# Static unrolling of the group loop on all five engines, with constant DRAM indices for group loads and stores

A Trainium2 kernel in raw Bass, reviewed for correctness before it was run.

## The reference

~~~python
import numpy as np
import jax
import jax.numpy as jnp
def _softmax(x, axis=-1):
    return jax.nn.softmax(x, axis=axis)
def _gelu(x):
    return jax.nn.gelu(x, approximate=True)
def _silu(x):
    return jax.nn.silu(x)
def _sigmoid(x):
    return jax.nn.sigmoid(x)
def _layernorm(x, axis=-1, eps=1e-05):
    m = jnp.mean(x, axis=axis, keepdims=True)
    v = jnp.var(x, axis=axis, keepdims=True)
    return (x - m) / jnp.sqrt(v + eps)
def _scatter_add(tgt, idx, src, axis=0):
    return tgt.at[idx].add(src)
def _segment_sum(src, seg, n):
    return jax.ops.segment_sum(src, seg, n)
kernel_name = 'mk_decoder_preln_d1_seqx_r8_fc74ea'
def setup_inputs(seed: int=0):
    np.random.seed(seed)
    _w = jnp.asarray
    def _rec_inputs():
        import jax
        import jax.numpy as jnp
        _rk = jax.random.key(seed)
        x = 7.22e-05 + 1 * jax.random.normal(jax.random.fold_in(_rk, 1), (128, 64, 128), jnp.float32)
        _lenS = 64 - jax.random.randint(jax.random.fold_in(_rk, 7), (128,), 0, max(1, 64 // 4) + 1, jnp.int32)
        _lenS2 = 64 - jax.random.randint(jax.random.fold_in(_rk, 8), (128,), 0, max(1, 64 // 4) + 1, jnp.int32)
        _ctx_1024P = jax.random.normal(jax.random.fold_in(_rk, 11), (128, 16, 128), jnp.float32)
        _ctx_1024c = jax.random.dirichlet(jax.random.fold_in(_rk, 511), 0.3 * jnp.ones((16,), jnp.float32), (128, 64))
        _ctx_1024t = jnp.einsum('bsk,bkd->bsd', _ctx_1024c, _ctx_1024P)
        _ctx_1024t = _ctx_1024t * jax.lax.rsqrt(jnp.mean(jnp.square(_ctx_1024t)) + 1e-12) * 0.953939
        ctx_1024 = 4.13588e-05 + 0.999923 * (_ctx_1024t + 0.3 * jax.random.normal(jax.random.fold_in(_rk, 611), (128, 64, 128), jnp.float32))
        return (x, ctx_1024)
    x, ctx_1024 = _rec_inputs()
    def _L0_attn_setup():
        import jax, jax.numpy as jnp
        import numpy as np
        DIM = 128
        NUM_HEADS = 16
        DIM_HEAD = 64
        POOL = 8
        SCALE = DIM_HEAD ** (-0.5)
        key = jax.random.key(seed)
        k1, k2, k3, k4 = jax.random.split(key, 4)
        inner = NUM_HEADS * DIM_HEAD
        x = jax.random.normal(k1, (4, 512, DIM), dtype=jnp.float32)
        Wqkv = jax.random.normal(k2, (DIM, 3 * inner), dtype=jnp.float32) * DIM ** (-0.5)
        Wo = jax.random.normal(k3, (inner, DIM), dtype=jnp.float32) * inner ** (-0.5)
        bo = jax.random.normal(k4, (DIM,), dtype=jnp.float32) * 0.01
        return {'x': x, 'Wqkv': Wqkv, 'Wo': Wo, 'bo': bo}
    _L0_attn_all = _L0_attn_setup()
    _L0_attn_in = {k: v for k, v in _L0_attn_all.items() if k in ('Wqkv', 'Wo', 'bo')}
    del _L0_attn_all
    def _L0_xattn_setup():
        import jax, jax.numpy as jnp
        import numpy as np
        N_HEADS = 16
        D_MODEL = 128
        D_K = D_MODEL // N_HEADS
        NEG_INF = -1000000000.0
        def _split_heads(x):
            B, S, _ = x.shape
            return x.reshape(B, S, N_HEADS, D_K).transpose(0, 2, 1, 3)
        key = jax.random.key(seed)
        ks = jax.random.split(key, 7)
        B, S, D = (4, 256, D_MODEL)
        scale = 1.0 / np.sqrt(D)
        return {'query': jax.random.normal(ks[0], (B, S, D), dtype=jnp.float32), 'key': jax.random.normal(ks[1], (B, S, D), dtype=jnp.float32), 'value': jax.random.normal(ks[2], (B, S, D), dtype=jnp.float32), 'Wq': jax.random.normal(ks[3], (D, D), dtype=jnp.float32) * scale, 'Wk': jax.random.normal(ks[4], (D, D), dtype=jnp.float32) * scale, 'Wv': jax.random.normal(ks[5], (D, D), dtype=jnp.float32) * scale, 'Wo': jax.random.normal(ks[6], (D, D), dtype=jnp.float32) * scale}
    _L0_xattn_all = _L0_xattn_setup()
    _L0_xattn_in = {k: v for k, v in _L0_xattn_all.items() if k in ('Wq', 'Wk', 'Wv', 'Wo')}
    del _L0_xattn_all
    def _L0_ffn_setup():
        import jax, jax.numpy as jnp
        import numpy as np
        DIM = 128
        E = 16
        TOPK = 2
        G = 4
        TOPK_G = 2
        INTER = 64
        N_SHARED = 2
        ROUTE_SCALE = 1.0
        def _gate(xf, gate_w, gate_b):
            scores = xf @ gate_w.T
            scores = jax.nn.softmax(scores.astype(jnp.float32), axis=-1)
            orig = scores
            scores = scores + gate_b
            T = xf.shape[0]
            sg = scores.reshape(T, G, E // G)
            group_scores = jax.lax.top_k(sg, 2)[0].sum(-1)
            _, gidx = jax.lax.top_k(group_scores, TOPK_G)
            keep = jax.nn.one_hot(gidx, G).sum(axis=1) > 0
            sg = jnp.where(keep[:, :, None], sg, -jnp.inf)
            scores = sg.reshape(T, E)
            _, idx = jax.lax.top_k(scores, TOPK)
            weights = jnp.take_along_axis(orig, idx, axis=1)
            weights = (weights * ROUTE_SCALE).astype(xf.dtype)
            return (weights, idx)
        key = jax.random.key(seed)
        ks = jax.random.split(key, 16)
        s = lambda fan_in: 1.0 / np.sqrt(fan_in)
        inp = {'x': jax.random.normal(ks[0], (4, 128, DIM), dtype=jnp.float32), 'gate_w': jax.random.normal(ks[1], (E, DIM), dtype=jnp.float32) * s(DIM), 'gate_b': jnp.zeros((E,), dtype=jnp.float32), 'We1': jax.random.normal(ks[2], (E, DIM, INTER), dtype=jnp.float32) * s(DIM), 'be1': jnp.zeros((E, INTER), dtype=jnp.float32), 'We2': jax.random.normal(ks[3], (E, INTER, DIM), dtype=jnp.float32) * s(INTER), 'be2': jnp.zeros((E, DIM), dtype=jnp.float32), 'We3': jax.random.normal(ks[4], (E, DIM, INTER), dtype=jnp.float32) * s(DIM), 'be3': jnp.zeros((E, INTER), dtype=jnp.float32), 'ws1': jax.random.normal(ks[5], (DIM, N_SHARED * INTER), dtype=jnp.float32) * s(DIM), 'bs1': jnp.zeros((N_SHARED * INTER,), dtype=jnp.float32), 'ws2': jax.random.normal(ks[6], (N_SHARED * INTER, DIM), dtype=jnp.float32) * s(N_SHARED * INTER), 'bs2': jnp.zeros((DIM,), dtype=jnp.float32), 'ws3': jax.random.normal(ks[7], (DIM, N_SHARED * INTER), dtype=jnp.float32) * s(DIM), 'bs3': jnp.zeros((N_SHARED * INTER,), dtype=jnp.float32)}
        return inp
    _L0_ffn_all = _L0_ffn_setup()
    _L0_ffn_in = {k: v for k, v in _L0_ffn_all.items() if k in ('gate_w', 'gate_b', 'We1', 'be1', 'We2', 'be2', 'We3', 'be3', 'ws1', 'bs1', 'ws2', 'bs2', 'ws3', 'bs3')}
    del _L0_ffn_all
    return {'x': x, 'ctx_1024': ctx_1024, 'L0_attn_Wqkv': _L0_attn_in['Wqkv'], 'L0_attn_Wo': _L0_attn_in['Wo'], 'L0_attn_bo': _L0_attn_in['bo'], 'L0_xattn_Wq': _L0_xattn_in['Wq'], 'L0_xattn_Wk': _L0_xattn_in['Wk'], 'L0_xattn_Wv': _L0_xattn_in['Wv'], 'L0_xattn_Wo': _L0_xattn_in['Wo'], 'L0_ffn_gate_w': _L0_ffn_in['gate_w'], 'L0_ffn_gate_b': _L0_ffn_in['gate_b'], 'L0_ffn_We1': _L0_ffn_in['We1'], 'L0_ffn_be1': _L0_ffn_in['be1'], 'L0_ffn_We2': _L0_ffn_in['We2'], 'L0_ffn_be2': _L0_ffn_in['be2'], 'L0_ffn_We3': _L0_ffn_in['We3'], 'L0_ffn_be3': _L0_ffn_in['be3'], 'L0_ffn_ws1': _L0_ffn_in['ws1'], 'L0_ffn_bs1': _L0_ffn_in['bs1'], 'L0_ffn_ws2': _L0_ffn_in['ws2'], 'L0_ffn_bs2': _L0_ffn_in['bs2'], 'L0_ffn_ws3': _L0_ffn_in['ws3'], 'L0_ffn_bs3': _L0_ffn_in['bs3']}
def reference(x, ctx_1024, L0_attn_Wqkv, L0_attn_Wo, L0_attn_bo, L0_xattn_Wq, L0_xattn_Wk, L0_xattn_Wv, L0_xattn_Wo, L0_ffn_gate_w, L0_ffn_gate_b, L0_ffn_We1, L0_ffn_be1, L0_ffn_We2, L0_ffn_be2, L0_ffn_We3, L0_ffn_be3, L0_ffn_ws1, L0_ffn_bs1, L0_ffn_ws2, L0_ffn_bs2, L0_ffn_ws3, L0_ffn_bs3):
    import jax
    import jax.numpy as jnp
    def _L0_attn_ref(x, Wqkv, Wo, bo):
        import jax, jax.numpy as jnp
        import numpy as np
        DIM = 128
        NUM_HEADS = 16
        DIM_HEAD = 64
        POOL = 8
        SCALE = DIM_HEAD ** (-0.5)
        b, t, _ = x.shape
        h, d = (NUM_HEADS, DIM_HEAD)
        qkv = x @ Wqkv
        qkv = qkv.reshape(b, t, 3, h, d)
        qkv = jnp.transpose(qkv, (2, 0, 3, 1, 4))
        q, k, v = (qkv[0], qkv[1], qkv[2])
        agent = q.reshape(b, h, POOL, t // POOL, d).mean(axis=3)
        s1 = jnp.einsum('bhid,bhjd->bhij', agent * SCALE, k)
        p1 = jax.nn.softmax(s1, axis=-1)
        v_agent = jnp.einsum('bhij,bhjd->bhid', p1, v)
        s2 = jnp.einsum('bhid,bhjd->bhij', q * SCALE, agent)
        p2 = jax.nn.softmax(s2, axis=-1)
        out = jnp.einsum('bhij,bhjd->bhid', p2, v_agent)
        out = jnp.transpose(out, (0, 2, 1, 3)).reshape(b, t, h * d)
        return out @ Wo + bo
    def _L0_xattn_ref(query, key, value, Wq, Wk, Wv, Wo):
        import jax, jax.numpy as jnp
        import numpy as np
        N_HEADS = 16
        D_MODEL = 128
        D_K = D_MODEL // N_HEADS
        NEG_INF = -1000000000.0
        def _split_heads(x):
            B, S, _ = x.shape
            return x.reshape(B, S, N_HEADS, D_K).transpose(0, 2, 1, 3)
        B, S, D = query.shape
        Q = _split_heads(query @ Wq.T)
        K = _split_heads(key @ Wk.T)
        V = _split_heads(value @ Wv.T)
        scores = jnp.einsum('bhqd,bhkd->bhqk', Q, K) / jnp.sqrt(jnp.float32(D_K))
        causal = jnp.where(jnp.tril(jnp.ones((S, S), dtype=bool)), 0.0, NEG_INF).astype(scores.dtype)
        scores = scores + causal[None, None, :, :]
        attn = jax.nn.softmax(scores, axis=-1)
        heads = jnp.einsum('bhqk,bhkd->bhqd', attn, V)
        concat = heads.transpose(0, 2, 1, 3).reshape(B, S, D)
        out = concat @ Wo.T
        return out
    def _L0_ffn_ref(x, gate_w, gate_b, We1, be1, We2, be2, We3, be3, ws1, bs1, ws2, bs2, ws3, bs3):
        import jax, jax.numpy as jnp
        import numpy as np
        DIM = 128
        E = 16
        TOPK = 2
        G = 4
        TOPK_G = 2
        INTER = 64
        N_SHARED = 2
        ROUTE_SCALE = 1.0
        def _gate(xf, gate_w, gate_b):
            scores = xf @ gate_w.T
            scores = jax.nn.softmax(scores.astype(jnp.float32), axis=-1)
            orig = scores
            scores = scores + gate_b
            T = xf.shape[0]
            sg = scores.reshape(T, G, E // G)
            group_scores = jax.lax.top_k(sg, 2)[0].sum(-1)
            _, gidx = jax.lax.top_k(group_scores, TOPK_G)
            keep = jax.nn.one_hot(gidx, G).sum(axis=1) > 0
            sg = jnp.where(keep[:, :, None], sg, -jnp.inf)
            scores = sg.reshape(T, E)
            _, idx = jax.lax.top_k(scores, TOPK)
            weights = jnp.take_along_axis(orig, idx, axis=1)
            weights = (weights * ROUTE_SCALE).astype(xf.dtype)
            return (weights, idx)
        shape = x.shape
        xf = x.reshape(-1, DIM)
        weights, idx = _gate(xf, gate_w, gate_b)
        combine = (jax.nn.one_hot(idx, E, dtype=xf.dtype) * weights[..., None]).sum(1)
        h1 = jnp.einsum('td,edi->tei', xf, We1) + be1
        h3 = jnp.einsum('td,edi->tei', xf, We3) + be3
        h = jax.nn.silu(h1) * h3
        yo = jnp.einsum('tei,eid->ted', h, We2) + be2
        y = jnp.einsum('te,ted->td', combine, yo)
        z = jax.nn.silu(xf @ ws1 + bs1) * (xf @ ws3 + bs3) @ ws2 + bs2
        return (y + z).reshape(shape)
    x = x + _L0_attn_ref(_layernorm(x, axis=-1), L0_attn_Wqkv, L0_attn_Wo, L0_attn_bo)
    x = x + _L0_xattn_ref(_layernorm(x, axis=-1), ctx_1024, ctx_1024, L0_xattn_Wq, L0_xattn_Wk, L0_xattn_Wv, L0_xattn_Wo)
    x = x + _L0_ffn_ref(_layernorm(x, axis=-1), L0_ffn_gate_w, L0_ffn_gate_b, L0_ffn_We1, L0_ffn_be1, L0_ffn_We2, L0_ffn_be2, L0_ffn_We3, L0_ffn_be3, L0_ffn_ws1, L0_ffn_bs1, L0_ffn_ws2, L0_ffn_bs2, L0_ffn_ws3, L0_ffn_bs3)
    return x
_drawn_inputs = setup_inputs
def setup_inputs(seed=0):
    import zlib
    import numpy as np
    out = dict(_drawn_inputs(seed))
    spreads = {'L0_ffn_gate_b': (0.0, 0.1),
     'L0_ffn_be1': (0.0, 0.636),
     'L0_ffn_be2': (0.0, 0.412),
     'L0_ffn_be3': (0.0, 0.661),
     'L0_ffn_bs1': (0.0, 0.1),
     'L0_ffn_bs2': (0.0, 0.1),
     'L0_ffn_bs3': (0.0, 0.1)}
    factors = {'L0_attn_bo': 4.568}
    for name, (base, spread) in spreads.items():
        noise = np.random.default_rng([zlib.crc32(name.encode()), seed]).standard_normal(out[name].shape)
        drawn = base * np.exp(spread * noise) if base else spread * noise
        out[name] = jnp.asarray(drawn.astype(out[name].dtype))
    for name, factor in factors.items():
        out[name] = (out[name] * factor).astype(out[name].dtype)
    return out
~~~

## The kernel before

This version passed the check below.

Parts that the change does not touch are left out, as marked.

~~~python
import numpy as np
import concourse.bass as bass
from concourse import mybir
from contextlib import ExitStack
def decoder_block(nc, x, ctx_in, Wqkv, Wo_a, bo, Wq, Wk, Wv, Wo_x, gate_w, gate_b,
                  We1, be1, We2, be2, We3, be3, ws1, bs1, ws2, bs2, ws3, bs3, out):
    fp32, bf16, fp32r = mybir.dt.float32, mybir.dt.bfloat16, mybir.dt.float32r
    ALU, ACT, AX = mybir.AluOpType, mybir.ActivationFunctionType, mybir.AxisListType.X
    B, S, D = x.shape
    P = 128
    GB = 16
    GROUPS = B // GB
    TOK = GB * S
    T = TOK // P
    QT = 4
    Q = T // QT
    H, POOL, DH = 16, 8, 64
    HI = H * POOL
    XH, XC = 16, 8
    HALF = XH // 2
    XQ = 4
    UX = T // 2
    E, EG, EI = 16, 4, 64
    EP = E // 2
    CH = 512
    CHUNKS = TOK // CH
    EPS = 1e-5
    AGENT_SCALE = DH ** -0.5 / (S // POOL)
    X_SCALE = XC ** -0.5
    MASKED = -1e9
    FAR, FARTHER = 1e30, 1e32
    x_v = x.rearrange("(g b) s d -> g (b s) d", b=GB).rearrange("g (t p) d -> g p t d", p=P)
    c_v = ctx_in.rearrange("(g b) s d -> g (b s) d", b=GB).rearrange("g (t p) d -> g p t d", p=P)
    o_v = out.rearrange("(g b) s d -> g (b s) d", b=GB).rearrange("g (t p) d -> g p t d", p=P)
    att = ["ctxT_0", "ctxT_1", "V_0", "V_1", "xnT1_0", "xnT1_1", "V_2", "V_3", "KT_0"]
    att += [f"M_{n}" for n in range(8)]
# ... lines 37 to 40 left out
    UNITS = CHUNKS * (EP + 1)
    PAIRED = [k for k in range(UNITS) if k % (EP + 1)]
    pair = [k % (EP + 1) - 1 if k % (EP + 1) else EP for k in range(UNITS)]
    RINGS = {"att": (att, 4),
             "h1": (["xnT3_0"] + [f"H1_{k}" for k in range(UNITS)], 1),
# ... lines 46 to 57 left out
    with ExitStack() as ctx:
        def sb(name, shape, dt=fp32):
            return ctx.enter_context(nc.sbuf_tensor(name, shape, dt))
        def sem(name):
            return ctx.enter_context(nc.semaphore(name))
        KQ = sb("KQ", [P, 8, TOK])
# ... lines 64 to 73 left out
        xwT = sb("xwT", [P, 4, D])
        woM = sb("woM", [P, 2, 2, D])
        w1h = sb("w1h", [P, E + 2, EI], fp32r)
        w3h = sb("w3h", [P, E + 2, EI], fp32r)
        w1l = sb("w1l", [P, E + 2, EI], fp32r)
        w3l = sb("w3l", [P, E + 2, EI], fp32r)
        w2 = sb("w2", [P, EP + 1, D])
        b1 = sb("b1", [P, EP + 1])
        b3 = sb("b3", [P, EP + 1])
        b2x = sb("b2x", [P, D])
        gwT = sb("gwT", [P, E])
        gb = sb("gb", [P, E])
        bo_b = sb("bo_b", [P, D])
        ident = sb("ident", [P, P])
        identb = sb("identb", [P, P], bf16)
        maskb = sb("maskb", [P, 2, HALF, S], bf16)
        pick = sb("pick", [P, 2, S], bf16)
        planes = sb("planes", [P, 4, 4])
        plane = sb("plane", [P, 4])
        onehot3 = sb("onehot3", [P, E], bf16)
        spread = sb("spread", [P, EP, 2, EI], bf16)
        down = sb("down", [P, E])
        mhalf = sb("mhalf", [P, T])
        xin = sb("xin", [P, T, D])
        cin = sb("cin", [P, T, D])
        xr = sb("xr", [P, T, D])
        xe = sb("xe", [P, T, D])
        xn = sb("xn", [P, T, D])
        xn3 = sb("xn3", [P, T, D])
        xo = xn3
        xnT = sb("xnT", [P, TOK + S])
        xnT3 = sb("xnT3", [P, TOK])
        xnT3h = sb("xnT3h", [P, TOK], fp32r)
        xnT3l = sb("xnT3l", [P, TOK], fp32r)
        stats = {kind: sb(f"stats_{kind}", [P, T, 6]) for kind in "ae"}
        norms = {kind: [sb(f"norm_{kind}{k}", [P, T]) for k in range(8)] for kind in "ae"}
        (va, rstda), (vb, rstdb) = norms["a"][6:], norms["e"][6:]
        pooled = sb("pooled", [P, GB * POOL])
        M = sb("M", [P, 2, GB, HI])
        e1 = sb("e1", [P, Q, 8, S])
        m1 = sb("m1", [P, 4, 4])
        l1 = sb("l1", [P, 8])
        r1 = sb("r1", [P, GB])
        m2 = sb("m2", [P, QT * H])
        l2 = sb("l2", [P, QT * H])
        r2 = sb("r2", [P, QT * H])
        p1T = sb("p1T", [P, QT, 2, HI])
        PXUT = sb("PXUT", [P, 2, GB, HI])
        PX, UT = PXUT[:, 0], PXUT[:, 1]
        U = PX
        e2 = UT[:, QT * Q:GB].rearrange("p (q t) h -> p q t h", q=Q)
        p2T = M[:, 1, 0:TOK // HI, :].rearrange("p b h -> p (b h)")
        diag_q, diag_k = [X.rearrange("p b h -> p (b h)").rearrange("p (a c) -> p a c", c=2 * D) for X in (PX, UT)]
        diag_o = M[:, 0].rearrange("p b h -> p (b h)").rearrange("p (a c) -> p a c", c=2 * D)
        ctxT = sb("ctxT", [P, TOK])
        Vb = sb("Vb", [P, T, XH // 2, 2, 2 * XC])
        mx = sb("mx", [P, XQ, HALF])
        lx = sb("lx", [P, 2, XQ, HALF])
        rx = sb("rx", [P, 2, XQ, HALF])
        PR = 3 * XQ
        pr_a = PXUT[:].rearrange("p a b h -> p (a b h)").rearrange("p (k h s) -> p k h s", k=2 * XQ, s=S)
        pr_b = KQ[:, 5:7, :].rearrange("p a n -> p (a n)").rearrange("p (k h s) -> p k h s", k=XQ, s=S)
        pr = [pr_a[:, k] for k in range(2 * XQ)] + [pr_b[:, k] for k in range(XQ)]
        PT = 2 * XQ
        pT = M[:].rearrange("p a b h -> p (a b h)").rearrange("p (k j q) -> p k j q", k=PT, q=P)
        On = KQ[:, 7, :].rearrange("p (a q) -> p a q", a=2)
        g1 = sb("g1", [P, T])
        g2 = sb("g2", [P, T])
        g3 = sb("g3", [P, T])
        gs = sb("gs", [P, T * EG])
        rank = sb("rank", [P, T * EG])
        kb = sb("kb", [P, T * EG])
        ga, gex, orig, sc, tv = [sb(f"gate{k}", [P, T, E]) for k in range(5)]
        beats = sb("beats", [P, T, EG, EG])
        ps6 = sb("ps6", [P, T * EG, 6])
        oh = sb("oh", [P, 2, T, E])
        comb = sb("comb", [P, T, 2 * E])
        combs = sb("combs", [P, T, P], bf16)
        combT = sb("combT", [P, TOK])
        combsT = sb("combsT", [P, TOK], bf16)
        sil = sb("sil", [P, 2, CH])
        hT = sb("hT", [P, 2, CH])
        two = [ctx.enter_context(nc.psum_tensor(f"banks{k}", [P, 1024], fp32)) for k in range(4)]
        banks = [two[k // 2][:, 512 * (k % 2):512 * (k % 2) + 512] for k in range(8)]
        bank = {"att": banks[0:4], "h1": banks[4:5], "h3": banks[5:6], "c": banks[6:7], "y": banks[7:8],
                "pt": banks[4:6], "ol": banks[6:7], "yx": banks[7:8]}
        full = {(r, k): sem(f"{r}{k}_full") for r, (_, n) in RINGS.items() for k in range(n)}
        loaded_q = [sem(f"loaded_q{s}") for s in range(3)]
        loaded_x, loaded_w, loaded_e, loaded_m = sem("loaded_x"), sem("loaded_w"), sem("loaded_e"), sem("loaded_m")
        diag_cleared, diag_ready, spread_wo = sem("diag_cleared"), sem("diag_ready"), sem("spread_wo")
        const_step, consts, plane_ready = sem("const_step"), sem("consts"), sem("plane_ready")
        setup_ps, setup_cp = sem("setup_ps"), sem("setup_cp")
        x_loaded, c_loaded, xr_ready = sem("x_loaded"), sem("c_loaded"), sem("xr_ready")
        var_ready, rstd_ready, xn_ready, xnT_ready = (
            sem("var_ready"), sem("rstd_ready"), sem("xn_ready"), sem("xnT_ready"))
        var3_ready, rstd3_ready, xn3_ready, xnT3_ready = (
            sem("var3_ready"), sem("rstd3_ready"), sem("xn3_ready"), sem("xnT3_ready"))
        w_split, hi_ready, lo_ready = sem("w_split"), sem("hi_ready"), sem("lo_ready")
        ctxT_ready, Kx_ready, V_ready = sem("ctxT_ready"), sem("Kx_ready"), sem("V_ready")
        pooled_ready, M_ready = sem("pooled_ready"), sem("M_ready")
        d1_ready, d2_ready, e1_ready, e2_ready = sem("d1_ready"), sem("d2_ready"), sem("e1_ready"), sem("e2_ready")
        p2_ready, p1T_ready, p2T_ready = sem("p2_ready"), sem("p1T_ready"), sem("p2T_ready")
        PX_ready, UT_ready, U_ready, attn_added = sem("PX_ready"), sem("UT_ready"), sem("U_ready"), sem("attn_added")
        Qx_ready, mx_ready, dx_ready, pr_ready = sem("Qx_ready"), sem("mx_ready"), sem("dx_ready"), sem("pr_ready")
        rx_ready, pn_ready, pT_ready = sem("rx_ready"), sem("pn_ready"), sem("pT_ready")
        On_ready, xattn_added = sem("On_ready"), sem("xattn_added")
        dg_ready, gex_ready, comb_ready, combT_ready = (
            sem("dg_ready"), sem("gex_ready"), sem("comb_ready"), sem("combT_ready"))
        sil_ready, hid_ready, hT_ready = sem("sil_ready"), sem("hid_ready"), sem("hT_ready")
        out_ready, stored = sem("out_ready"), sem("stored")
        vec_a, vec_e = sem("vec_a"), sem("vec_e")
        LINKS_A, LINKS_E = 40, 28
        read = {"gate": (dg_ready, 1, 0), "combS": (combT_ready, 3, 0), "combT_0": (combT_ready, 3, 1),
                "combT_1": (combT_ready, 3, 2)}
        for n in range(2):
            read |= {f"xnT1_{n}": (xnT_ready, 4, n), f"xnT2_{n}": (xnT_ready, 4, 2 + n),
                     f"xnT3_{n}": (hi_ready, 2, n), f"ctxT_{n}": (ctxT_ready, 2, n), f"KT_{n}": (Kx_ready, 2, n),
                     f"QT_{n}": (Qx_ready, 2, n), f"Y_{n}": (out_ready, 2, n), f"s2_{n}": (d2_ready, 2, n),
                     f"p1T_{n}": (p1T_ready, 2, n), f"p2T_{n}": (p2T_ready, 2, n), f"Ya_{n}": (attn_added, 2, n)}
        for n in range(4):
            read |= {f"V_{n}": (V_ready, 4, n), f"s1_{n}": (d1_ready, 4, n), f"PX_{n}": (PX_ready, 4, n),
                     f"UT_{n}": (UT_ready, 4, n), f"U_{n}": (U_ready, 4, n)}
        for n in range(8):
            read |= {f"M_{n}": (M_ready, 8, n)}
        for n in range(XQ * UX):
            u, q = n // XQ, n % XQ
            read |= {f"S_{n}": (dx_ready, 3 * UX, 3 * u + q - 1) if q else (pr_ready, XQ * UX, n),
                     f"PT_{n}": (pT_ready, XQ * UX, n)}
        for u in range(UX):
            read |= {f"OL_{u}": (On_ready, UX, u), f"Yx_{u}": (xattn_added, UX, u)}
        for k in range(UNITS):
            read[f"H1_{k}"] = (sil_ready, UNITS, k)
            if k in PAIRED:
                read |= {f"H3_{k}": (hid_ready, len(PAIRED), PAIRED.index(k)), f"C_{k}": (hT_ready, UNITS, k)}
            else:
                read[f"H3_{k}"] = (hT_ready, UNITS, k)
        block = ctx.enter_context(nc.Block())
        def ps(name):
            return bank[place[name][0]][place[name][1]]
        def wait_free(pe, g, name):
            ring, k, use, _, at = place[name]
            if use:
                signal, per, n = read[RINGS[ring][0][at - RINGS[ring][1]]]
                pe.wait_ge(signal, g * per + n + 1)
            elif ring == "yx":
                pe.wait_ge(out_ready, CHUNKS * g)
            elif ring == "att" and k % 2 == 0:
                pe.wait_ge(pr_ready, XQ * UX * g)
        def wait_full(eng, g, name):
            ring, k, use, per, _ = place[name]
            eng.wait_ge(full[ring, k], g * per + use + 1)
        def fulled(name):
            return full[place[name][:2]]
        def run(eng, both):
            both(None, 0)
            with eng.Fori(0, GROUPS - 1) as e:
                both(e, e + 1)
            both(GROUPS - 1, None)
        SETUP = [("T", 0), ("X", 0), ("T", 1), ("T", 2)] + [("W", s) for s in range(6)]
        @block.sync
        def _(sp):
            for s in range(3):
                third = slice(H * DH * s, H * DH * s + H * DH)
                sp.dma_start(wqkv[:, third], Wqkv[:, third]).then_inc(loaded_q[s], 16)
            sp.dma_start(woa, Wo_a.rearrange("(b p) d -> p b d", p=P)).then_inc(loaded_w, 16)
            sp.dma_start(xin[:], x_v[0]).then_inc(x_loaded, 16)
            sp.dma_start(cin[:], c_v[0]).then_inc(c_loaded, 16)
            sp.dma_start(gb[:], gate_b.partition_broadcast(P)).then_inc(loaded_m, 16)
            sp.dma_start(bo_b[:], bo.partition_broadcast(P)).then_inc(loaded_m, 16)
            sp.dma_start(w2[:, 0:EP, :], We2.rearrange("(p a) i d -> (a i) p d", a=2)).then_inc(loaded_m, 16)
            sp.dma_start(w2[:, EP, :], ws2).then_inc(loaded_m, 16)
            with nc.allow_non_contiguous_dma("biases, a column each, once"):
                for b_sb, be, bs in ((b1, be1, bs1), (b3, be3, bs3)):
                    sp.dma_start(b_sb[:, 0:EP], be.rearrange("(p a) i -> (a i) p", a=2)).then_inc(loaded_m, 16)
                    sp.dma_start(b_sb[:, EP:EP + 1], bs.rearrange("(p a) -> p a", a=1)).then_inc(loaded_m, 16)
            sp.wait_ge(consts, 1)
            sp.dma_start(b2x[0:E, :], be2).then_inc(loaded_m, 16)
            sp.dma_start(b2x[E:E + 1, :], bs2.rearrange("(a d) -> a d", a=1)).then_inc(loaded_m, 16)
            sp.wait_ge(consts, 3)
            sp.wait_ge(setup_cp, 2)
            for s in range(2):
                for b in range(2):
                    for gq in range(4):
                        sp.dma_start(woM[32 * gq + 16 * b:32 * gq + 16 * b + 16, s, b, :],
                                     xwT[32 * gq + 16 * s:32 * gq + 16 * s + 16, 3, :]).then_inc(spread_wo, 16)
            sp.wait_ge(setup_cp, 4)
            for w_sb, we, ws in ((w1, We1, ws1), (w3, We3, ws3)):
                sp.dma_start(w_sb[:, 0:E, :], we.rearrange("e d i -> d e i")).then_inc(loaded_e, 16)
                sp.dma_start(w_sb[:, E:E + 2, :], ws.rearrange("d (e i) -> d e i", i=EI)).then_inc(loaded_e, 16)
            with sp.Fori(1, GROUPS) as g:
                sp.wait_ge(xr_ready, g)
                sp.dma_start(xin[:], x_v[bass.ds(g, 1)].rearrange("a p t d -> (a p) t d")).then_inc(x_loaded, 16)
                sp.wait_ge(ctxT_ready, 2 * g)
                sp.dma_start(cin[:], c_v[bass.ds(g, 1)].rearrange("a p t d -> (a p) t d")).then_inc(c_loaded, 16)
        @block.gpsimd
        def _(pool):
            steps = [0]
            def step(ins):
                steps[0] += 1
                ins.then_inc(const_step, 1)
                pool.wait_ge(const_step, steps[0])
            step(nc.gpsimd.memset(b2x[:], 0.0))
            nc.gpsimd.memset(mhalf[:], -0.5).then_inc(consts, 1)
            nc.gpsimd.memset(ident[:], 0.0)
            nc.gpsimd.memset(onehot3[:], 0.0)
            nc.gpsimd.memset(pick[:], 0.0)
            nc.gpsimd.memset(maskb[:], 0.0)
            nc.gpsimd.memset(beats[:], 0.0)
            step(nc.gpsimd.memset(planes[:], X_SCALE))
            step(nc.gpsimd.affine_select(out=ident[:], in_=ident[:], compare_op=ALU.not_equal, fill=1.0, base=0,
                                         pattern=[[-1, P]], channel_multiplier=1))
            nc.gpsimd.tensor_copy(identb[:], ident[:]).then_inc(consts, 1)
            nc.gpsimd.memset(woM[:], 0.0)
            nc.gpsimd.memset(p1T[:], 0.0)
            nc.gpsimd.memset(Vb[:], 0.0)
            nc.gpsimd.memset(xnT[:, TOK:TOK + S], 0.0)
            nc.gpsimd.memset(combs[:], 0.0)
            nc.gpsimd.memset(combT[:], 0.0)
            step(nc.gpsimd.memset(comb[:], 0.0))
            nc.gpsimd.memset(comb[:, :, E:E + 1], 1.0)
            nc.gpsimd.iota(down[:], pattern=[[-1, E]], base=E, channel_multiplier=0,
                           allow_small_or_imprecise_dtypes=True)
            for k in range(3):
                step(nc.gpsimd.affine_select(out=onehot3[:], in_=onehot3[:], compare_op=ALU.not_equal, fill=1.0,
                                             base=-E * k, pattern=[[-1, E]], channel_multiplier=1))
            step(nc.gpsimd.affine_select(out=planes[:], in_=planes[:], compare_op=ALU.is_ge, fill=0.0, base=0,
                                         pattern=[[-XC, 4], [-4 * XC, 4]], channel_multiplier=1))
            step(nc.gpsimd.affine_select(out=planes[:], in_=planes[:], compare_op=ALU.is_ge, fill=0.0, base=XC - 1,
                                         pattern=[[XC, 4], [4 * XC, 4]], channel_multiplier=-1))
            for q in range(XQ):
                rr = slice(32 * q, 32 * q + 32)
                for a in range(2):
                    step(nc.gpsimd.affine_select(out=maskb[rr, a], in_=maskb[rr, a], compare_op=ALU.is_ge, fill=MASKED,
                                                 base=32 * a, pattern=[[0, HALF], [-1, S]], channel_multiplier=1))
                    step(nc.gpsimd.affine_select(out=pick[rr, a], in_=pick[rr, a], compare_op=ALU.not_equal, fill=1.0,
                                                 base=32 * a, pattern=[[-1, S]], channel_multiplier=1))
            nc.gpsimd.tensor_copy(spread[:].rearrange("r p a i -> r (p a) i"),
                                  onehot3[:].unsqueeze(2).to_broadcast([P, E, EI])).then_inc(consts, 1)
            def store(e, c):
                pool.wait_ge(out_ready, CHUNKS * e + c + 1)
                dst = o_v[e] if isinstance(e, int) else o_v[bass.ds(e, 1)].rearrange("a p t d -> (a p) t d")
                pool.dma_start(dst[:, QT * c:QT * c + QT, :], xo[:, QT * c:QT * c + QT, :]).then_inc(stored, 16)
            def both(e, g):
                if g is not None:
                    pool.wait_ge(var_ready, 2 * g + 1)
                    nc.gpsimd.tensor_tensor(rstda[:], va[:], mhalf[:], ALU.pow).then_inc(rstd_ready, 1)
                if e is not None:
                    pool.wait_ge(var3_ready, e + 1)
                    nc.gpsimd.tensor_tensor(rstdb[:], vb[:], mhalf[:], ALU.pow).then_inc(rstd3_ready, 1)
                    for n in range(2):
                        half = slice(512 * n, 512 * n + 512)
                        pool.wait_ge(hi_ready, 2 * e + n + 1)
                        nc.gpsimd.tensor_tensor(xnT3l[:, half], xnT3[:, half], xnT3h[:, half].bitcast(fp32),
                                                ALU.subtract).then_inc(lo_ready, 1)
                if g is not None:
                    pool.wait_ge(xn_ready, 2 * g + 1)
                    if e is not None:
                        pool.wait_ge(xattn_added, UX * g)
                    else:
                        pool.wait_ge(loaded_m, 16 * 10)
                    nc.gpsimd.tensor_tensor(xr[:], xin[:], bo_b[:].unsqueeze(1).to_broadcast([P, T, D]),
                                            ALU.add).then_inc(xr_ready, 1)
                if e is not None:
                    store(e, 0)
                if g is not None:
                    pool.wait_ge(var_ready, 2 * g + 2)
                    nc.gpsimd.tensor_tensor(rstda[:], va[:], mhalf[:], ALU.pow).then_inc(rstd_ready, 1)
                if e is not None:
                    store(e, 1)
                if g is not None:
                    for k in range(XQ * UX):
                        u, q = k // XQ, k % XQ
                        pool.wait_ge(rx_ready, 2 * UX * g + k // 2 + 1)
                        p = pr[k % PR]
                        nc.gpsimd.tensor_tensor(p, p, rx[:, u % 2, q].unsqueeze(2).to_broadcast([P, HALF, S]),
                                                ALU.mult).then_inc(pn_ready, 1)
            run(pool, both)
            pool.wait_ge(stored, 16 * CHUNKS * GROUPS)
        @block.tensor
        def _(pe):
            mm, turn_over = nc.tensor.matmul, nc.tensor.transpose
            pe.wait_ge(consts, 2)
            for n, (kind, s) in enumerate(SETUP):
                dst = two[n % 3]
                if n >= 3:
                    pe.wait_ge(setup_cp, n - 2)
                if kind == "T":
                    pe.wait_ge(loaded_q[s], 16)
                    for k in range(8):
                        c0 = (8 * s + k) * P
                        last = turn_over(dst[:, P * k:P * k + P], wqkv[:, c0:c0 + P], ident[:])
                elif kind == "W":
                    if s == 0:
                        pe.wait_ge(setup_cp, 4)
                    if s == 4:
                        pe.wait_ge(diag_ready, 2)
                    for k in range(4):
                        h2 = 4 * (s % 2) + k
                        a = wT[:, (0, 0, 16)[s // 2] + h2, :]
                        b = (diag_k, diag_q, diag_o)[s // 2][:, h2, :]
                        last = mm(dst[:, 256 * k:256 * k + 256], a, b, start=True, stop=True)
                else:
                    pe.wait_ge(loaded_x, 16 * 5)
                    for k in range(4):
                        turn_over(dst[:, P * k:P * k + P], xw[:, k, :], ident[:])
                    last = turn_over(dst[:, 512:512 + E], gw, ident[0:E, 0:E])
                last.then_inc(setup_ps, 1)
            pe.wait_ge(setup_cp, len(SETUP))
            pe.wait_ge(consts, 3)
            def four(g, name, src, n):
                wait_free(pe, g, name)
                for t in range(4):
                    last = turn_over(ps(name)[:, P * t:P * t + P], src[:, 4 * n + t, :], ident[:])
                last.then_inc(fulled(name), 1)
            def turn_comb(e, c):
                name = f"combT_{c}"
                wait_free(pe, e, name)
                for t in range(4):
                    last = turn_over(ps(name)[0:2 * E, P * t:P * t + P], comb[:, 4 * c + t, :], ident[:])
                last.then_inc(fulled(name), 1)
            def up(e, k):
                c = k // (EP + 1)
                t0, p = CH * c, pair[k]
                if k % (EP + 1) == 0:
                    pe.wait_ge(lo_ready, 2 * e + c + 1)
                xh, xl = xnT3h[:, t0:t0 + CH], xnT3l[:, t0:t0 + CH]
                for ring, wh, wl in (("H1", w1h, w1l), ("H3", w3h, w3l)):
                    name = f"{ring}_{k}"
                    wait_free(pe, e, name)
                    mm(ps(name)[:], wh[:, 2 * p:2 * p + 2, :], xl, start=True, stop=False)
                    mm(ps(name)[:], wl[:, 2 * p:2 * p + 2, :], xh, start=False, stop=False)
                    mm(ps(name)[:], wh[:, 2 * p:2 * p + 2, :], xh, start=False, stop=True).then_inc(fulled(name), 1)
            def weight(e, k):
                name = f"C_{k}"
                c = k // (EP + 1)
                wait_free(pe, e, name)
                mm(ps(name)[:], spread[:, pair[k], :, :], combsT[:, CH * c:CH * c + CH], start=True,
                   stop=True).then_inc(fulled(name), 1)
            def down_to(e, k):
                c, n = k // (EP + 1), k % (EP + 1)
                name = f"Y_{c}"
                if n == 0:
                    wait_free(pe, e, name)
                pe.wait_ge(hT_ready, UNITS * e + k + 1)
                for t in range(4):
                    mm(ps(name)[:, P * t:P * t + P], hT[:, k % 2, P * t:P * t + P], w2[:, pair[k], :],
                       start=(n == 0 and t == 0), stop=False, skip_group_check=True)
                if n == EP:
                    pe.wait_ge(combT_ready, 3 * e + 2 + c)
                    for t in range(4):
                        t0 = CH * c + P * t
                        last = mm(ps(name)[:, P * t:P * t + P], combT[:, t0:t0 + P], b2x[:],
                                  start=False, stop=True, skip_group_check=True)
                    last.then_inc(fulled(name), 1)
            def unit(e, k):
                if e is None:
                    return
                up(e, k)
                if k in PAIRED:
                    weight(e, k)
                if k == EP + 1:
                    turn_comb(e, 0)
                if k:
                    down_to(e, k - 1)
                if k == EP + 1:
                    turn_comb(e, 1)
            def scores_1(g, n):
                name = f"s1_{n}"
                wait_free(pe, g, name)
                if n == 0:
                    pe.wait_ge(M_ready, 8 * g + 4)
                for k in range(4):
                    b = 4 * n + k
                    last = mm(ps(name)[:, P * k:P * k + P], M[:, 0, b, :], xnT[:, S * b:S * b + P],
                              start=True, stop=True)
                last.then_inc(fulled(name), 1)
            def scores_2(g, q):
                name = f"s2_{q}"
                wait_free(pe, g, name)
                if q == 0:
                    pe.wait_ge(M_ready, 8 * g + 8)
                for k in range(8):
                    b, r = 8 * q + k, k % 2
                    last = mm(ps(name)[64 * r:64 * r + 64, P * (k // 2):P * (k // 2) + P],
                              xnT[:, S * b:S * b + S], M[:, 1, b, :], start=True, stop=True)
                last.then_inc(fulled(name), 1)
            def turn_probs(g, q):
                name = f"p1T_{q}"
                wait_free(pe, g, name)
                pe.wait_ge(e1_ready, 2 * g + q + 1)
                for t in range(4):
                    last = turn_over(ps(name)[:, P * t:P * t + P],
                                     e1[:, q, 2 * t:2 * t + 2, :].rearrange("p b s -> p (b s)"), ident[:])
                last.then_inc(fulled(name), 1)
                name = f"p2T_{q}"
                wait_free(pe, g, name)
                pe.wait_ge(p2_ready, 2 * g + q + 1)
# ... lines 471 to 549 left out
            def moments(g, n):
                A = A1 if n < 4 else A2
# ... lines 552 to 556 left out
            def both(e, g):
                if g is not None:
                    pe.wait_ge(c_loaded, 16 * g + 16)
                    four(g, "ctxT_0", cin, 0)
                    four(g, "ctxT_1", cin, 1)
                if e is not None:
                    turn(e, UX - 1)
# ... lines 564 to 616 left out
                if g is not None:
# ... lines 618 to 647 left out
                    for q in range(Q):
# ... lines 649 to 653 left out
                        last.then_inc(fulled(f"Ya_{q}"), 1)
                else:
                    for k in range(4, 11):
                        unit(e, k)
# ... lines 658 to 697 left out
        def _(act):
# ... lines 699 to 702 left out
            for n, (kind, s) in enumerate(SETUP):
# ... lines 704 to 716 left out
                elif kind == "W":
                    dst = (A1, A2, Wvo)[s // 2]
                    cp(dst[:, 8 * (s % 2):8 * (s % 2) + 8, :], src).then_inc(setup_cp, 1)
                else:
                    cp(xwT[:], src[:, 0:4, :])
                    cp(gwT[:], two[n % 3][:, 512:512 + E]).then_inc(setup_cp, 1)
            act.wait_ge(plane_ready, 1)
            def moved(g, name, dst, ready, src=None):
                wait_full(act, g, name)
                cp(dst, ps(name)[:] if src is None else src).then_inc(ready, 1)
            def silu(e, k):
                if e is None:
# ... lines 729 to 742 left out
            def K_moved(g, n):
                if isinstance(g, int) and g == 0:
                    act.wait_ge(w_split, 4)
                wait_full(act, g, f"KT_{n}")
# ... lines 747 to 769 left out
            def exp_x(g, k):
                u, q = k // XQ, k % XQ
                p = pr[k % PR]
                if q == 0:
# ... lines 774 to 777 left out
                    last.then_inc(pr_ready, 1)
                else:
                    act.wait_ge(dx_ready, 3 * UX * g + 3 * u + q)
                    nc.scalar.activation(p, p, ACT.Exp).then_inc(pr_ready, 1)
# ... lines 782 to 872 left out
        def _(dve):
            V = nc.vector
# ... lines 875 to 884 left out
            def link(ins, g, kind="a"):
                links[kind] += 1
                signal, per = (vec_a, LINKS_A) if kind == "a" else (vec_e, LINKS_E)
                ins.then_inc(signal, 1)
                dve.wait_ge(signal, per * g + links[kind])
            def norm(g, kind, src, var):
# ... lines 891 to 901 left out
                V.scalar_tensor_tensor(ve[:], diff2[:], 0.25, sqd2[:], ALU.mult, ALU.add).then_inc(var, 1)
            def apply(kind, src, dst, rstd_r, count, ready, halfway=lambda: None):
                mean, rstd = norms[kind][0], norms[kind][7]
                dve.wait_ge(rstd_r, count)
                for t in range(T):
                    if t == QT:
                        halfway()
                    last = V.tensor_scalar(dst[:, t, :], src[:, t, :], mean[:, t:t + 1], rstd[:, t:t + 1],
                                           ALU.subtract, ALU.mult)
                last.then_inc(ready, 1)
# ... lines 912 to 977 left out
            def result(e, c):
                if e is None:
                    return
                wait_full(dve, e, f"Y_{c}")
                V.tensor_tensor(xo[:, 4 * c:4 * c + 4, :], xe[:, 4 * c:4 * c + 4, :],
                                ps(f"Y_{c}")[:].rearrange("p (t d) -> p t d", d=D), ALU.add).then_inc(out_ready, 1)
            def soften(g, q):
# ... lines 985 to 993 left out
                V.tensor_tensor(e2[:, q].rearrange("p t (h i) -> p (t h) i", i=POOL), s2,
                                m2[:].unsqueeze(2).to_broadcast([P, QT * H, POOL]), ALU.subtract).then_inc(d2_ready, 1)
            def normalise_2(g, q):
                dve.wait_ge(e2_ready, 2 * g + q + 1)
                e2v = e2[:, q].rearrange("p t (h i) -> p (t h) i", i=POOL)
                link(V.tensor_reduce(l2[:], e2v, AX, ALU.add), g)
                link(V.reciprocal(r2[:], l2[:]), g)
                V.tensor_tensor(e2v, e2v, r2[:].unsqueeze(2).to_broadcast([P, QT * H, POOL]),
                                ALU.mult).then_inc(p2_ready, 1)
            def sums_1(g, q):
# ... lines 1004 to 1006 left out
            def maxima(g, u):
                for q in range(XQ):
# ... lines 1009 to 1011 left out
                    if q == 0:
                        V.tensor_reduce(mx[:, q], sv, AX, ALU.max, negate=True).then_inc(mx_ready, 1)
                    else:
                        link(V.tensor_reduce(mx[:, q], sv, AX, ALU.max), g)
                        V.tensor_tensor(pr[k % PR], sv, mx[:, q].unsqueeze(2).to_broadcast([P, HALF, S]),
# ... lines 1017 to 1032 left out
            def both(e, g):
# ... lines 1034 to 1036 left out
                if g is not None:
                    dve.wait_ge(x_loaded, 16 * g + 16)
                    norm(g, "a", xin, var_ready)
                if e is not None:
                    add_x(e, UX - 2)
                if g is not None:
                    apply("a", xin, xn, rstd_ready, 2 * g + 1, xn_ready)
                if e is None:
                    dve.wait_ge(loaded_m, 16 * 10)
# ... lines 1046 to 1066 left out
                if g is not None:
# ... lines 1068 to 1094 left out
                    apply("a", xr, xn, rstd_ready, 2 * g + 2, xn_ready, lambda: hidden(e, 13))
                else:
                    for k in range(4, 10):
                        hidden(e, k)
# ... lines 1099 to 1116 left out
                if e is not None:
                    dve.wait_ge(stored, 16 * CHUNKS * (e + 1))
                    assert links["e"] == LINKS_E, links
            run(dve, both)
_INS = ['x', 'ctx_1024', 'L0_attn_Wqkv', 'L0_attn_Wo', 'L0_attn_bo', 'L0_xattn_Wq', 'L0_xattn_Wk', 'L0_xattn_Wv',
        'L0_xattn_Wo', 'L0_ffn_gate_w', 'L0_ffn_gate_b', 'L0_ffn_We1', 'L0_ffn_be1', 'L0_ffn_We2', 'L0_ffn_be2',
        'L0_ffn_We3', 'L0_ffn_be3', 'L0_ffn_ws1', 'L0_ffn_bs1', 'L0_ffn_ws2', 'L0_ffn_bs2', 'L0_ffn_ws3', 'L0_ffn_bs3']
def kernel(**inputs):
    import concourse.bacc as bacc
    from concourse.bass_utils import run_bass_kernel_spmd
    nc = bacc.Bacc("TRN2", target_bir_lowering=False, num_devices=1)
    arrays, args = {}, []
    for name in _INS:
        a = np.ascontiguousarray(inputs[name])
        arrays[f"in_{name}"] = a
        args.append(nc.dram_tensor(f"in_{name}", a.shape, mybir.dt.from_np(a.dtype), kind="ExternalInput").ap())
    out = nc.dram_tensor("out_x", arrays["in_x"].shape, mybir.dt.float32, kind="ExternalOutput").ap()
# ... lines 1134 to 1137 left out
~~~

## The change

The kernel pipelines eight groups of sixteen sequences, overlapping the tail of group `e` with the head of group `e + 1`. This version replaces each engine's runtime loop over the groups with a Python loop, so every trip is emitted with constant semaphore targets. The DMAs of `x`, `ctx` and the result then index DRAM with a plain integer instead of a register-held slice. The aim is to remove branches and register arithmetic from the instruction streams while leaving the schedule as it was.

~~~diff
--- before.py
+++ after.py
@@ -225,9 +225,9 @@
         def fulled(name):
             return full[place[name][:2]]
         def run(eng, both):
             both(None, 0)
-            with eng.Fori(0, GROUPS - 1) as e:
+            for e in range(GROUPS - 1):
                 both(e, e + 1)
             both(GROUPS - 1, None)
         SETUP = [("T", 0), ("X", 0), ("T", 1), ("T", 2)] + [("W", s) for s in range(6)]
         @block.sync
@@ -259,13 +259,13 @@
             sp.wait_ge(setup_cp, 4)
             for w_sb, we, ws in ((w1, We1, ws1), (w3, We3, ws3)):
                 sp.dma_start(w_sb[:, 0:E, :], we.rearrange("e d i -> d e i")).then_inc(loaded_e, 16)
                 sp.dma_start(w_sb[:, E:E + 2, :], ws.rearrange("d (e i) -> d e i", i=EI)).then_inc(loaded_e, 16)
-            with sp.Fori(1, GROUPS) as g:
+            for g in range(1, GROUPS):
                 sp.wait_ge(xr_ready, g)
-                sp.dma_start(xin[:], x_v[bass.ds(g, 1)].rearrange("a p t d -> (a p) t d")).then_inc(x_loaded, 16)
+                sp.dma_start(xin[:], x_v[g]).then_inc(x_loaded, 16)
                 sp.wait_ge(ctxT_ready, 2 * g)
-                sp.dma_start(cin[:], c_v[bass.ds(g, 1)].rearrange("a p t d -> (a p) t d")).then_inc(c_loaded, 16)
+                sp.dma_start(cin[:], c_v[g]).then_inc(c_loaded, 16)
         @block.gpsimd
         def _(pool):
             steps = [0]
             def step(ins):
@@ -310,10 +310,9 @@
             nc.gpsimd.tensor_copy(spread[:].rearrange("r p a i -> r (p a) i"),
                                   onehot3[:].unsqueeze(2).to_broadcast([P, E, EI])).then_inc(consts, 1)
             def store(e, c):
                 pool.wait_ge(out_ready, CHUNKS * e + c + 1)
-                dst = o_v[e] if isinstance(e, int) else o_v[bass.ds(e, 1)].rearrange("a p t d -> (a p) t d")
-                pool.dma_start(dst[:, QT * c:QT * c + QT, :], xo[:, QT * c:QT * c + QT, :]).then_inc(stored, 16)
+                pool.dma_start(o_v[e][:, QT * c:QT * c + QT, :], xo[:, QT * c:QT * c + QT, :]).then_inc(stored, 16)
             def both(e, g):
                 if g is not None:
                     pool.wait_ge(var_ready, 2 * g + 1)
                     nc.gpsimd.tensor_tensor(rstda[:], va[:], mhalf[:], ALU.pow).then_inc(rstd_ready, 1)
~~~

## The check

The check is the build for the chip, then a run in the instruction-level simulator with its race detector on. The run must end, and the outputs must be finite and agree with the reference within bounds. The ways it can end:

A. it passes
B. a data race: two accesses to the same memory (SBUF, PSUM or DRAM) that nothing orders, a PSUM bank conflict among them
C. a semaphore race: a wait that different increments can meet, or an increment or clear that is not ordered with a wait and can change what the wait sees
D. deadlock or hang: instructions wait on each other for ever, whether the build finds the cycle, the simulator stops, or the run times out
E. NaN or inf turns up in an output or on the way
F. wrong values: finite, but they differ from the reference by more than the check allows
G. a read of memory that was never written or still holds another tile's data, or an access out of bounds
H. the build refuses the kernel: no space, an operand or instruction that the hardware rules do not allow, or a check of the builder such as low-precision accumulation
I. the chip stops the program with an error

## The review, before the run

**Trip counts.** `GROUPS = B // GB = 128 // 16 = 8`. The old body ran for e = 0..6 with g = 1..7, and `range(GROUPS - 1)` with `both(e, e + 1)` gives the same trips. The prologue `both(None, 0)` and epilogue `both(GROUPS - 1, None)` are unchanged. The sync loop covers 1..7 before and after. All five engines are converted together, so increments and waits still pair.

**Trace-time state.** This is the chief risk, because `both` is now traced nine times instead of three. The one visible counter spanning a trip is `links`, used as `dve.wait_ge(signal, per * g + links[kind])`.
- `assert links["e"] == LINKS_E` already held in two successive traced calls, so `links["e"]` must be reset per call.
- For kind "a", the loop body had to wait for `40 * g + 1..40` after the prologue had already counted to 40. Without a reset the old version would not have passed.
- `steps` in the Pool block is used in setup only.
- Buffer rotation (`hT[:, k % 2]`, `pr[k % PR]`, `rx[:, u % 2]`) depends on the index inside a group, never on a running count.

**Integer `e` and `g`.** The value `e = 0` is now a Python int, so a bare `if e:` would drop group 0's tail. Every visible test is `is None` or `is not None`, including those in `unit`, `silu` and `result`. `K_moved` tests `isinstance(g, int) and g == 0`, so the one-time `w_split` wait stays in group 0. `lambda: hidden(e, 13)` is called inside the same `both`, so no late binding occurs.

**Buffers across groups.**
- `xin`: DVE finishes its reads before `xn_ready`. Pool waits for that, reads `xin` and raises `xr_ready`. Sync waits `xr_ready, g` before reloading. Safe.
- `cin`: PE transposes it, its copies raise `ctxT_ready`, and sync waits for `2 * g`. Safe.
- `xo`/`xn3`: Pool stores after `out_ready`, and DVE waits `stored, 16 * CHUNKS * (e + 1)` before the next trip. Both stores must land. Safe.
- `xr`: Pool waits `xattn_added, UX * g` before overwriting it. Safe.
- PSUM: `wait_free` covers reuse within a group with `g * per + n + 1`. Its branches on `pr_ready` and `out_ready` cover the first use in the next group. The values are identical, now constants.

**Ordering lost with the loop.** The old code relied on semaphores for its cross-engine group hand-offs, and none of the visible ones names the loop. A branch is not a completion fence, so removing it should remove no needed edge. Some cross-trip hazards lie in left-out lines, but the old run executed the same dynamic sequence under the detector.

**Wait values.** Constants reach 320 on `vec_a` (40 × 8) and 256 on `stored`. The constant 256 was already used in Pool's final wait. No range problem appears.

**DMA shapes.** `x_v[g]`, `c_v[g]` and `o_v[e]` have the `[p, t, d]` form that `x_v[0]`, `c_v[0]` and the old integer branch of `store` already used. Offsets stay within eight groups. `x_loaded` and `c_loaded` have one DMA in flight each.

**Size.** The streams grow several-fold. The Trainium skill's "Advanced Engine Details and Errata" gives a small instruction cache, which concerns fetch cost and not results. Arithmetic, SBUF and PSUM allocation, and semaphore count are unchanged.

**Least trust:** the left-out bodies of `both` on PE, ACT and DVE, where a hidden per-call counter or truthiness test would matter. The old three-call structure makes either unlikely.

Chances: A 90%, B 3%, C 2%, D 2%, E 0.3%, F 1%, G 0.4%, H 1%, I 0.3%.

Forecast: A

## The result

The version passed the check. It also gave the right result on a Trainium2 chip.

## Which parts matter

Each of these was run through the same check:

- the change without its part at lines 229 to 229 (from `with eng.Fori(0, GROUPS - 1) as e:`) of the kernel before: passed the check
- the change without its part at lines 263 to 267 (from `with sp.Fori(1, GROUPS) as g:`) of the kernel before: passed the check
- the change without its part at lines 314 to 315 (from `dst = o_v[e] if isinstance(e, int) else o_v[bass.ds(e, 1)].rearrange("`) of the kernel before: passed the check

## Why

The loop is unrolled by `for e in range(GROUPS - 1):`. With `GROUPS = B // GB = 128 // 16 = 8`, its body is traced for e = 0..6 with g = 1..7, the same trips as `eng.Fori(0, GROUPS - 1)`. `both(None, 0)` and `both(GROUPS - 1, None)` are untouched. Each wait that was an expression in a register, such as `pe.wait_ge(c_loaded, 16 * g + 16)`, becomes the constant it held on that trip.

**State kept while tracing.** The body is now traced seven times instead of once. `link` waits for `per * g + links[kind]`, so `links` must restart on each call.
- The kernel before had already traced three calls of `both`, two of them with e set. `assert links["e"] == LINKS_E, links` had to hold in both of those.
- Had `links["a"]` run on, the loop body at g = 1 would have waited for 40 + 41 = 81 when the engine had posted only 41. That slip would have kept the earlier version from passing.
- Kept and restarted per call, the targets end at 40 × 8 = 320 for `vec_a`.

**Group 0 as a plain integer.** `e` is now 0 and not a register on the first trip. The visible tests read `is None` or `is not None`. A test written `if e:` would have skipped group 0's tail, and later waits on its increments would have stalled. `K_moved` asks `isinstance(g, int) and g == 0`, so its wait on `w_split` is still emitted for group 0 alone.

**Buffers carried between groups.**
- `xin`: Pool waits for `xn_ready`, reads `xin` and raises `xr_ready`. Sync reloads only after `sp.wait_ge(xr_ready, g)`.
- `cin`: the reload stands behind `sp.wait_ge(ctxT_ready, 2 * g)`, which counts both halves of every earlier group.
- `xo`, the same memory as `xn3`: two stores share `stored`, but DVE waits for the full total, `16 * CHUNKS * (e + 1)`, before the next trip. A wait for only the first 16 would not have told which store had landed.
- `x_loaded` and `c_loaded`: each has one load in flight, since the next is issued only after its data was consumed.

**PSUM.** `wait_free` uses `g * per + n + 1` when a bank is reused within a group. For a ring's first use it has branches for `yx` and for the even banks of `att` only. The odd banks of `att` come after an even bank's wait in PE order, as `ctxT_1` does after `ctxT_0`. For the other rings the order comes through the data. For instance `Y_0` uses the bank of `Yx_3`, and `up` waits on `lo_ready`, which follows the third norm, which reads what `xattn_added` reports. Some links of that chain are in lines left out.

**Addresses.** `x_v[g]`, `c_v[g]` and `o_v[e]` have the form that `x_v[0]` and the old integer branch of `store` already used.

**The runs with a part left out.** All three passed.
- With `Fori` kept in `run` and the sync loop unrolled, or the reverse, looping and unrolled engines still meet at the semaphores. The check found no order that the loop itself had been supplying.
- Without the change at lines 314 to 315, the integer branch serves.
- With `Fori` in `run` and the new `store`, `o_v[e]` with a register index also passes, so the old `bass.ds` form was not needed for this check.

The evidence does not show whether unrolling makes the kernel faster, nor how large the streams become. The left-out bodies on PE, ACT and DVE are vouched for by the run and not by reading.

## On a chip

A simulator pass leaves open how a real chip's timing orders engines and DMAs, but this version was also run on a Trainium2 chip and gave the right result. Fetch cost stays open: the Trainium skill's "Advanced Engine Details and Errata" gives an instruction cache of only two 16 KB lines, 256 instructions each, outside TensorE, and no timing is shown.

## The review in hindsight

The forecast was right. The deciding step was on trace-time state: the old version already traced `both` three times, so `links` had to restart per call, and a carried count would have tripped the assert. The second was checking that, in the code shown, `e = 0` meets tests against None and no bare truth test.

Two statements are looser than the code. "All five engines are converted together, so increments and waits still pair" gives a reason that is not needed: the runs with one loop form kept pass too, because the wait values shown depend on the trip and not on how the trip is emitted. The calls of `run` on PE and ACT are also in left-out lines.

"Its branches on `pr_ready` and `out_ready` cover the first use in the next group" holds for `yx` and for `att`, whose odd banks follow an even bank's wait in PE order. Rings such as `h1`, `c` and `y` get no wait there on first use, and rely on the chain of data dependences. The conclusion stands, but that PSUM suspicion was closed by a line that does not cover it.

## What to carry to other kernels

When a runtime loop becomes a Python loop, check what the tracing itself carries from call to call: a counter that is added to a per-trip base must restart, and tests must tell 0 from None. Then check that every order between trips is carried by the instructions of the body and not by the loop: here, between engines, by semaphores with a target that depends on the trip. Here loops and unrolled streams could be mixed between engines and still pass. Where two DMAs share a semaphore, look for a wait on the full total, since the Trainium skill's "DMA: Bandwidth & Descriptors" says an intermediate value does not tell which bytes have landed.
